# A change to a kernel

A Trainium2 kernel in raw Bass. Each change is traced through the code before it is run; then its result is given, and at the end why.

## The inputs

From the reference program:

~~~python
kernel_name = 'mk_seq_preln_d1_jaxref_r4_d73c2d'
_drawn_inputs = setup_inputs
def setup_inputs(seed: int=0):
    np.random.seed(seed)
    _w = jnp.asarray
    def _L0_attn_setup():
        import jax, jax.numpy as jnp
        import numpy as np
        D_MODEL = 256
        NUM_HEADS = 16
        B, S = (1, 1024)
        key = jax.random.key(seed)
        kx, kq, kk, kv, ko = jax.random.split(key, 5)
        std = (1.0 / D_MODEL) ** 0.5
        def trunc(k):
            return std * jax.random.truncated_normal(k, -3.0, 3.0, (D_MODEL, D_MODEL), dtype=jnp.float32)
        return {'x': jax.random.normal(kx, (B, S, D_MODEL), dtype=jnp.float32), 'W_Q': trunc(kq), 'W_K': trunc(kk), 'W_V': trunc(kv), 'W_O': trunc(ko)}
    _L0_attn_in = _L0_attn_setup()
    def _L0_ffn_setup():
        import jax, jax.numpy as jnp
        import numpy as np
        HIDDEN = 256
        MOE_FF = 128
        SHARED_FF = 704
        NUM_EXPERTS = 16
        TOP_K = 2
        NORM_TOPK = True
        key = jax.random.key(seed)
        ks = jax.random.split(key, 8)
        s = 0.02
        return {'layer_input': jax.random.normal(ks[0], (1, 512, HIDDEN), dtype=jnp.float32), 'gate_w': jax.random.normal(ks[1], (NUM_EXPERTS, HIDDEN), dtype=jnp.float32) * s, 'w_gate_up': jax.random.normal(ks[2], (NUM_EXPERTS, HIDDEN, 2 * MOE_FF), dtype=jnp.float32) * s, 'w_down': jax.random.normal(ks[3], (NUM_EXPERTS, MOE_FF, HIDDEN), dtype=jnp.float32) * s, 'shared_w_gate': jax.random.normal(ks[4], (SHARED_FF, HIDDEN), dtype=jnp.float32) * s, 'shared_w_up': jax.random.normal(ks[5], (SHARED_FF, HIDDEN), dtype=jnp.float32) * s, 'shared_w_down': jax.random.normal(ks[6], (HIDDEN, SHARED_FF), dtype=jnp.float32) * s, 'shared_gate_w': jax.random.normal(ks[7], (1, HIDDEN), dtype=jnp.float32) * s}
    _L0_ffn_in = _L0_ffn_setup()
    _d = {'L0_attn_x': _L0_attn_in['x'], 'L0_attn_W_Q': _L0_attn_in['W_Q'], 'L0_attn_W_K': _L0_attn_in['W_K'], 'L0_attn_W_V': _L0_attn_in['W_V'], 'L0_attn_W_O': _L0_attn_in['W_O'], 'L0_ffn_gate_w': _L0_ffn_in['gate_w'], 'L0_ffn_w_gate_up': _L0_ffn_in['w_gate_up'], 'L0_ffn_w_down': _L0_ffn_in['w_down'], 'L0_ffn_shared_w_gate': _L0_ffn_in['shared_w_gate'], 'L0_ffn_shared_w_up': _L0_ffn_in['shared_w_up'], 'L0_ffn_shared_w_down': _L0_ffn_in['shared_w_down'], 'L0_ffn_shared_gate_w': _L0_ffn_in['shared_gate_w']}
    _x0 = _d['L0_attn_x']
    _d['L0_attn_x'] = jax.random.normal(jax.random.fold_in(jax.random.key(seed), 1), (8, 512, 256), dtype=_x0.dtype)
    del _x0
    return _d
def setup_inputs(seed=0):
    import zlib
    import numpy as np
    out = dict(_drawn_inputs(seed))
    spreads = {}
    factors = {'L0_ffn_gate_w': 7.261,
     'L0_ffn_w_gate_up': 6.734,
     'L0_ffn_w_down': 6.73,
     'L0_ffn_shared_w_gate': 4.117,
     'L0_ffn_shared_w_up': 4.06,
     'L0_ffn_shared_w_down': 4.078,
     'L0_ffn_shared_gate_w': 8.0}
    for name, (base, spread) in spreads.items():
        noise = np.random.default_rng([zlib.crc32(name.encode()), seed]).standard_normal(out[name].shape)
        drawn = base * np.exp(spread * noise) if base else spread * noise
        out[name] = jnp.asarray(drawn.astype(out[name].dtype))
    for name, factor in factors.items():
        out[name] = (out[name] * factor).astype(out[name].dtype)
    return out
~~~

## The kernel

This version passes the check below. Parts that the changes do not touch are left out, as marked.

~~~python
import concourse.bass as bass
from concourse import mybir
from contextlib import ExitStack
P = 128
B, S, D = 8, 512, 256
H, DH = 16, 16
DK = D // P
TB = S // P
NT = B * TB
HU = 8
GH = 4
UNITS = H // HU
GROUPS = HU // GH
STRIP = P // GH
E = 16
# ... lines 16 to 27 left out
def block_of(head, kt):
    slot, half = divmod(head, HALVES)
# ... lines 30 to 54 left out
def steps_of_batch(it):
    before, this, after = it >= 1, it < B, it + 1 < B
    def only(condition, *steps):
        return list(steps) if condition else []
    old, new = it - 1, it + 1
    steps = only(before, ("PV", (old, 1)))
    steps += phase_steps(it, 0, this, before, {(0, 1): only(before, ("oT", (old, 1))),
# ... lines 62 to 64 left out
                                               (1, 3): only(before, ("PV", (old, 2)))})
    steps += only(before, ("PV", (old, 3))) + only(this, ("mT", (it, 0)))
    steps += only(after, ("Q", (new, 1))) + only(before, ("oT", (old, 2)), ("oT", (old, 3))) + only(after, ("K", (new, 1)))
    steps += phase_steps(it, 1, this, this, {(0, 1): only(before, ("oTT", (old, 0)), ("oTT", (old, 1))),
                                             (0, 3): only(before, ("O", (old, 0)), ("O", (old, 1)), ("moments_x1", old)),
                                             (1, 0): only(after, ("V", (new, 0))) + only(it == B - 1, ("W", 0)),
                                             (1, 1): only(after, ("V", (new, 1))),
                                             (1, 2): only(it + 2 < B, ("moments_x", it + 2)) + only(it == B - 1, ("W", 1)),
                                             (1, 3): only(this, ("PV", (it, 0)))})
    steps += only(it == B - 1, ("W", 2), ("W", 3)) + only(it >= 2, ("R", old - 1))
    steps += only(before, ("x2T", (old, 0)), ("x2T", (old, 1))) + only(this, ("oT", (it, 0)), ("mT", (it, 1)))
    steps += only(before, ("L", (old, 0)), ("L", (old, 1)))
    steps += only(it == B, ("W", 4), ("W", 5), ("R", old))
# ... lines 78 to 84 left out
class Schedule:
    def __init__(self):
        self.batches = [START_STEPS] + [steps_of_batch(it) for it in range(B + 1)]
# ... lines 88 to 120 left out
        self.engine, self.sem, self.n = engine, sem, 0
# ... lines 122 to 139 left out
def build_attention(nc, ctx, ident, stacks, projected, w_lo, x, wq, wk, wv, wo, gates, shared_up, shared_down, logits_all, top, index,
# ... lines 141 to 147 left out
    def sem(name):
        return ctx.enter_context(nc.semaphore(name))
    w_hi = sb("w_hi", [P, 4, DK, D], f32r)
# ... lines 151 to 154 left out
    zeros = sb("zeros", [P, D], f32)
    xb = sb("xb", [P, TB, D], f32)
    xn = sb("xn", [P, TB, D], f32)
# ... lines 158 to 174 left out
    wstage = probs[:, 0, 0:4 * DK * D].rearrange("p (n k d) -> p n k d", n=4, k=DK)
# ... lines 176 to 180 left out
    o_tok = sb("o_tok", [P, TB, D], f32)
    oT_hi, oT_lo = sb("oT_hi", [P, DK, S], f32r), sb("oT_lo", [P, DK, S], f32r)
    x1 = sb("x1", [P, TB, D], f32)
    xn2 = sb("xn2", [P, TB, D], f32)
# ... lines 185 to 211 left out
    x1_v = x1_dram.rearrange("(b t p) d -> b p t d", b=B, p=P)
    xn2_v = xn2_dram.rearrange("(b t p) d -> b p t d", b=B, p=P)
# ... lines 214 to 230 left out
    def _(sp):
# ... lines 232 to 253 left out
        def zero_rows(n):
            if n == 0:
                sp.wait_ge(zeros_made, 1)
            sp.dma_start(xg_dram[n * 4:(n + 1) * 4].rearrange("t p d -> p t d"), zeros[:, :].unsqueeze(1).to_broadcast([P, 4, D])).then_inc(zero_rows_out, 16)
        def shared_weights(n):
            src, hi, _ = chunks[n]
            if n == 0:
                sp.wait_ge(scores_ready, GROUPS * PAIRS * UNITS * (B - 1))
                sp.wait_ge(stack_out, 16 * WRITES_U * UNITS * B)
# ... lines 263 to 265 left out
        def body(it):
            before, this, after = it >= 1, it < B, it + 1 < B
            if it + 2 < B:
# ... lines 269 to 279 left out
            if it == B - 1:
# ... lines 281 to 293 left out
            if it == B - 1:
# ... lines 295 to 298 left out
            if it == B:
# ... lines 300 to 317 left out
        for it in range(B + 1):
            body(it)
        sp.wait_ge(x1_out, 16 * B)
        sp.wait_ge(xn2_out, 16 * B)
# ... lines 322 to 324 left out
    def _(pool):
        chain = Chain(pool, pool_chain)
        ticks = Ticks(pool, pool_ticks, lambda: pool.tensor_tensor(out=pool_scratch[:, 0:1], in0=minus_half[0:1, 0:1],
                                                                   in1=minus_half[0:1, 0:1], op=ALU.add))
        def layer_norm(n, source, target, apply=True):
            mv = mean_var[n]
            chain.step(pool.tensor_scalar(out=rstd[n][:, :], in0=mv[:, :, 1], scalar1=EPS, scalar2=None, op0=ALU.add))
# ... lines 332 to 339 left out
            for t in range(TB):
                out = pool.tensor_scalar(out=target[:, t, :], in0=source[:, t, :], scalar1=mv[:, t, 0:1],
                                         scalar2=rstd[n][:, t:t + 1], op0=ALU.subtract, op1=ALU.mult)
# ... lines 343 to 359 left out
        def norm_x1(b):
# ... lines 361 to 365 left out
            if b < B - 1:
# ... lines 367 to 391 left out
        for it in range(B + 1):
            if it + 1 < B:
# ... lines 394 to 397 left out
            if it < B:
# ... lines 399 to 401 left out
            if it == B - 1:
                shared_lower(0)
                shared_lower(1)
            if it < B:
                masks(it, 1)
            if it == B - 1:
# ... lines 408 to 469 left out
    def _(dve):
        ticks = Ticks(dve, dve_ticks, lambda: dve.memset(dve_scratch[:, :], 0.0))
        chain = Chain(dve, dve_chain)
        def normalised(n, source, target, done):
            for t in range(TB):
                out = dve.tensor_scalar(out=target[:, t, :], in0=source[:, t, :], scalar1=mean_var[n][:, t, 0:1],
                                        scalar2=rstd[n][:, t:t + 1], op0=ALU.subtract, op1=ALU.mult)
            out.then_inc(done, 1)
# ... lines 478 to 485 left out
        def lower(kind, which, hi_part, lo_part, scale=1.0):
            dve.wait_ge(hi_done, plan.upto("hi", kind, which))
            dve.scalar_tensor_tensor(out=lo_part, in0=ps_w[:, plan.bank(kind, which), :], scalar=scale,
                                     in1=hi_part.bitcast(f32), op0=ALU.mult, op1=ALU.subtract).then_inc(freed["dve"], 1)
        def step(kind, which):
# ... lines 491 to 508 left out
            elif kind == "oT":
# ... lines 510 to 514 left out
                dve.tensor_tensor(out=o_tok[:, :, head * DH:(head + GH) * DH].rearrange("p t (h d) -> p t h d", h=GH), in0=v[:, :, :, 0:DH],
                                  in1=inverse[:, :, :].unsqueeze(3).to_broadcast([P, TB, GH, DH]), op=ALU.mult).then_inc(freed["dve"], 1)
            elif kind == "O":
# ... lines 518 to 520 left out
                dve.tensor_tensor(out=x1[:, 2 * n:2 * n + 2, :], in0=bank.rearrange("p (t d) -> p t d", t=2),
                                  in1=x1[:, 2 * n:2 * n + 2, :], op=ALU.add).then_inc(freed["dve"], 1)
# ... lines 523 to 525 left out
            elif kind == "moments_x1":
                dve.wait_ge(freed["dve"], plan.freed("O", (which, 1))[1])
                moments(1, x1)
                if which == B - 1:
# ... lines 530 to 561 left out
    def _(pe):
# ... lines 563 to 578 left out
        def project_tokens(kind, which, parts, n):
            out = bank_for(kind, which)
            for t in (2 * which[1], 2 * which[1] + 1):
                for k in range(DK):
                    made = exact_product(pe, out[:, (t % 2) * D:(t % 2 + 1) * D], tuple(v[:, k, t * P:(t + 1) * P] for v in parts),
# ... lines 584 to 600 left out
        def score_pair(b, u, g, p):
# ... lines 602 to 604 left out
            for kt in range(TB):
                for hh in range(GH):
                    pair, col, width = block_of(hh, kt)
                    if pair == p:
                        slot, half = divmod(g * GH + hh, HALVES)
# ... lines 610 to 688 left out
            for kind, which in part:
                step(kind, which)
FF = 704
FT = (FF + P - 1) // P
FF_LAST = FF - (FT - 1) * P
F = 128
EW = DK * 2 * F + D
UP_COLS, DOWN_COLS = DK * 2 * FF, FT * D
MOE_TILES = (2 * B * S + E * (P - 1)) // P
MOE_TILES += -MOE_TILES % 4
MOE_TILES += -MOE_TILES % 8
TILE_PAIRS = MOE_TILES // 2
FOUR = 4
assert TILE_PAIRS % FOUR == 0
X_BANK, UP_BANK, H_BANK, Y_BANK = 0, 2, 4, 6
# ... lines 704 to 713 stand in the diff
    first = sum(counts[:7 * (b - FIRST) + j])
    return range(first, first + TILES_BESIDE[b][j])
def ffn_views(stacks, projected, w_lo):
    up_hi, up_lo, down_hi = stacks[:, 0:UP_COLS], stacks[:, UP_COLS:2 * UP_COLS], stacks[:, 2 * UP_COLS:2 * UP_COLS + DOWN_COLS]
    down_lo = w_lo[:, 0:3].rearrange("p n k d -> p (n k d)")
    stage, rows, others = (projected[:, a:b].bitcast(mybir.dt.float32)
                           for a, b in ((0, 2 * EW), (2 * EW, 2 * EW + TB * D), (2 * EW + TB * D, 2 * EW + 2 * TB * D)))
    return ((up_hi, up_lo), (down_hi, down_lo), stage.rearrange("p (two n) -> p two n", two=2),
            rows.rearrange("p (t d) -> p t d", t=TB), others.rearrange("p (t d) -> p t d", t=TB))
def build_ffn(nc, ctx, stacks, projected, w_lo, logits_all, top, index, slots, experts_of_four, weight, gate, x1_dram, xn2_dram, xg_dram, yg_dram, y1_dram,
              ident, experts, out):
    f32, f32r, bf16 = mybir.dt.float32, mybir.dt.float32r, mybir.dt.bfloat16
    ALU, ACT, AX = mybir.AluOpType, mybir.ActivationFunctionType, mybir.AxisListType
    def sb(name, shape, dt=f32):
        return ctx.enter_context(nc.sbuf_tensor(name, shape, dt))
    def sem(name):
        return ctx.enter_context(nc.semaphore(name))
    (up_hi, up_lo), (down_hi, down_lo), stage, xn, x1 = ffn_views(stacks, projected, w_lo)
    ex = sb("ex", [P, E, 2, EW], f32r)
    places, first = {}, 2 * EW + 2 * TB * D
    for name, size in (("iota_e", E), ("iota_t", MOE_TILES), ("index_f", NT * 2), ("args", 2 * NT), ("exps", 2 * NT), ("total", E),
                       ("tiles_f", E), ("tiles_to", E), ("tiles_from", E), ("base", E), ("slot_f", 2 * NT), ("expert_f", MOE_TILES)):
        places[name] = projected[:, first:first + size].bitcast(f32)
        first += size
    iota_e, iota_t, total, tiles_f, tiles_to, tiles_from, base, expert_f = (
        places[n] for n in ("iota_e", "iota_t", "total", "tiles_f", "tiles_to", "tiles_from", "base", "expert_f"))
    index_f = places["index_f"].rearrange("p (t c) -> p t c", c=2)
    args, exps, slot_f = (places[n].rearrange("p (c t) -> p c t", c=2) for n in ("args", "exps", "slot_f"))
    earlier, ones = sb("earlier", [P, P], bf16), sb("ones", [P, P], bf16)
    both, tiles_i = sb("both", [P, NT, E], bf16), sb("tiles_i", [P, E], mybir.dt.int32)
    xT_hi = stacks[:, 2 * UP_COLS + DOWN_COLS:2 * UP_COLS + DOWN_COLS + DK * S].rearrange("p (k t) -> p k t", k=DK)
    xT_lo = sb("xT_lo_f", [P, DK, S], f32r)
    silu, h = sb("silu", [P, 2, S]), sb("h", [P, 2, S])
    h_hi, h_lo = sb("h_hi", [P, FT, S], f32r), sb("h_lo", [P, FT, S], f32r)
    xgT_hi, xgT_lo = xT_hi, xT_lo
# ... lines 749 to 755 stand in the diff
    hot = y1[:, :, :].rearrange("p t d -> p (t d)").rearrange("p (c t e) -> p c t e", c=2, t=NT)
    counted = stage[:, :, :].rearrange("p two n -> p (two n)").rearrange("p (n c) -> p n c", n=3)
    sums_of = [y1[:, :, :], stage[:, :, :].rearrange("p two n -> p (two n)")[:, 0:TB * D].rearrange("p (t d) -> p t d", t=TB), x1]
    counts, incl = (counted[:, n].rearrange("p (e t) -> p e t", e=E) for n in range(2))
    excl, one_col = incl, counted[:, 2]
    rank = x1[:, 0:2, :].rearrange("p t d -> p (t d)").rearrange("p (t e) -> p t e", t=NT)
    slot_of = rank
    passed = y1[:, :, :].rearrange("p t d -> p (t d)")[:, 0:MOE_TILES // 2 * E].rearrange("p (n e) -> p n e", e=E)
    ps = ctx.enter_context(nc.psum_tensor("ps_f", [P, 8, BANK], f32))
    stage_in, w_hi_done, w_split = [sem("stage_in0"), sem("stage_in1")], sem("w_hi_done"), sem("w_split")
    xn_in, x1_in, x1_left = sem("xn_in"), sem("x1_in_f"), sem("x1_left")
    xT_ready, xT_hi_done, xT_split = sem("xT_ready"), sem("xT_hi_done"), sem("xT_split")
    up_ready, silu_done, h_done, h_hi_done, h_split = (sem(n) for n in ("up_ready", "silu_done", "h_done", "h_hi_done", "h_split"))
    down_ready, y_done = sem("down_ready"), sem("y_done")
    rows_in, scattered = [sem("rows_in0"), sem("rows_in1")], [sem("scattered0"), sem("scattered1")]
    moe_in, moe_out = ([sem(f"moe_{name}{n}") for n in range(FOUR)] for name in ("in", "out"))
    m_xT, m_xT_hi, m_xT_split = sem("m_xT"), sem("m_xT_hi"), sem("m_xT_split")
# ... lines 773 to 784 stand in the diff
    xg_pairs, yg_pairs = (v.rearrange("(q t) p d -> q p t d", t=2) for v in (xg_dram, yg_dram))
    SCATTERS = 2 * TB * 16
    def item(view, n):
        return view[n] if isinstance(n, int) else view[bass.ds(n, 1)].squeeze(0)
    def two_halves(ahead, first_half, between, second_half):
# ... lines 790 to 796 stand in the diff
        four_pairs(0, True)
        with engine.Fori(FOUR, TILE_PAIRS - 2 * FOUR + 1, FOUR) as q:
            four_pairs(q, True)
        four_pairs(TILE_PAIRS - FOUR, False)
    def expert(e, part, lo, hi):
        return ex[:, e, part, lo:hi] if isinstance(e, int) else ex[:, bass.ds(e, 1), part, lo:hi].rearrange("p o n -> p (o n)")
    def width(j):
        return P if j < FT - 1 else FF_LAST
    block = ctx.enter_context(nc.Block())
    @block.sync
    def _(sp):
        def load_xn(b):
            sp.dma_start(xn[:, :, :], item(xn2_v, b)).then_inc(xn_in, 16)
        def load_x1(b):
            sp.wait_ge(x1_left, 16 * b)
            sp.dma_start(x1[:, :, :], item(x1_v, b)).then_inc(x1_in, 16)
        def load_next_xn(b, more):
            if more:
                sp.wait_ge(xT_ready, DK * (b + 1))
                load_xn(b + 1)
        def rows_of(b):
            if b >= 2:
                sp.wait_ge(scattered[b % 2], SCATTERS * (b // 2))
            sp.dma_start(srow[:, b % 2], xn2_v[b]).then_inc(rows_in[b % 2], 16)
        def first_half(b, more):
            load_next_xn(b, more)
# ... lines 823 to 825 left out
            for e in range(EXPERTS_FROM[b], EXPERTS_FROM[b + 1]):
# ... lines 827 to 829 left out
                if e % 2 and e // 2 < B - 2:
                    rows_of(e // 2 + 2)
            sp.wait_ge(y_done, TB * (b + 1))
            sp.dma_start(item(y1_v, b), x1[:, :, :]).then_inc(x1_left, 16)
        def load_pair(q, n):
            if not (isinstance(q, int) and q < FOUR):
                sp.wait_ge(m_xT, q - (FOUR - 1))
            sp.dma_start(xg[:, n], item(xg_pairs, q)).then_inc(moe_in[n], 16)
        def store_pair(q, n):
            sp.wait_ge(m_y, q + 1)
            sp.dma_start(item(yg_pairs, q), y_e[n]).then_inc(moe_out[n], 16)
        def four_pairs(q, more):
            for n in range(FOUR):
                if more:
                    load_pair(q + FOUR + n, n)
                if n >= 1:
                    store_pair(q + n - 1, n - 1)
            store_pair(q + FOUR - 1, FOUR - 1)
        def tiles():
            for par in range(2):
# ... lines 850 to 868 stand in the diff
                    old, t = divmod(m, TB)
# ... lines 870 to 876 stand in the diff
                sp.dma_start(item(y1_v, b), x1[:, :, :]).then_inc(x1_left, 16)
            else:
                sp.wait_ge(both_added, NT)
                sp.dma_start(item(out_v, b), x1[:, :, :]).then_inc(x1_left, 16)
        for b in range(2):
            rows_of(b)
        two_halves(lambda b: None, first_half, tiles, second_half)
        for n in range(2):
            sp.wait_ge(result_out[n], 16 * ((B - n) // 2))
        sp.wait_ge(x1_left, 16 * B)
    @block.gpsimd
    def _(pool):
        xg_rows, yg_rows = (v.rearrange("n p d -> (n p) d") for v in (xg_dram, yg_dram))
        pool.iota(iota_e[:, :], pattern=[[1, E]], base=0, channel_multiplier=0, allow_small_or_imprecise_dtypes=True).then_inc(consts_done, 1)
# ... lines 891 to 895 left out
                           pattern=[[1, P]], channel_multiplier=-1).then_inc(consts_done, 1)
        pool.memset(one_col, 1.0).then_inc(consts_done, 1)
        pool.wait_ge(slots_ready, 1)
        for n in range(NT):
            b, t = divmod(n, TB)
            if t == 0:
                pool.wait_ge(rows_in[b % 2], 16 * (b // 2 + 1))
            for c in range(2):
                pool.indirect_dma_start(out=xg_rows, out_offset=bass.IndirectOffsetOnAxis(ap=slots[:, c, n:n + 1], axis=0),
                                        in_=srow[:, b % 2, t, :], in_offset=None).then_inc(scattered[b % 2], 16)
        for par in range(2):
            pool.wait_ge(scattered[par], SCATTERS * PARITY)
        for n in range(FOUR):
            pool.wait_ge(moe_out[n], 4 * TILE_PAIRS)
# ... lines 910 to 923 stand in the diff
            for j in range(FT + 1):
                n = b * FT + j
                if j < FT:
                    act.wait_ge(up_ready, n + 1)
                    act.wait_ge(h_done, n - 1 if j else n)
                    act.activation(silu[0:width(j), j % 2, :], ps[0:width(j), 2 + 2 * (j % 2), :], ACT.Silu).then_inc(silu_done, 1)
                if j > 0:
                    act.wait_ge(h_done, n)
                    if j == 1:
                        act.wait_ge(down_ready, b * 2)
                    act.activation(h_hi[0:width(j - 1), j - 1, :], h[0:width(j - 1), (j - 1) % 2, :], ACT.Copy).then_inc(h_hi_done, 1)
                if beside and j >= 1:
                    beside(j - 1)
            if more:
                split_xT(b + 1)
        def first_half(b, more):
            def split_expert(i):
                e = EXPERTS_FROM[b] + i
                if e < EXPERTS_FROM[b + 1]:
                    act.wait_ge(stage_in[e % 2], 8 * (e - e % 2) + 16)
                    act.activation(expert(e, 0, 0, EW), stage[:, e % 2, :], ACT.Copy).then_inc(w_hi_done, 1)
            shared(b, more, split_expert)
        def split_x(q, n):
            act.wait_ge(m_xT, q + 1)
            act.activation(xgT_hi[:, n % 2, :], ps[:, X_BANK + n % 2, :], ACT.Copy).then_inc(m_xT_hi, 1)
# ... lines 949 to 956 left out
        def result(q, n):
            act.wait_ge(m_down, q + 1)
            if not (isinstance(q, int) and q < FOUR):
                act.wait_ge(moe_out[n], 4 * (q - n))
            act.activation(y_e[n], ps[:, Y_BANK + n % 2, :].rearrange("p (t d) -> p t d", t=2), ACT.Copy).then_inc(m_y, 1)
        def four_pairs(q, more):
            silu_pair(q, 0)
            split_x(q + 2, 2)
            silu_pair(q + 1, 1)
            split_h(q, 0)
            split_x(q + 3, 3)
            silu_pair(q + 2, 2)
            split_h(q + 1, 1)
            result(q, 0)
            silu_pair(q + 3, 3)
# ... lines 972 to 982 stand in the diff
            for par in range(2):
                split_x(par, par)
            fours_loop(act, four_pairs)
        act.wait_ge(args_ready, 2)
        act.activation(exps[:, :, :], args[:, :, :], ACT.Exp).then_inc(exps_ready, 1)
        two_halves(split_xT, first_half, tiles, shared)
    @block.vector
    def _(dve):
        chain = Chain(dve, routing_steps)
        def do(instruction):
            chain.step(instruction)
            chain.wait()
        def exponents():
            dve.tensor_tensor(out=args[:, 0, :], in0=top[:, :, 1], in1=top[:, :, 0], op=ALU.subtract).then_inc(args_ready, 1)
            dve.tensor_scalar(out=args[:, 1, :], in0=logits_all[:, :, E], scalar1=-1.0, scalar2=None, op0=ALU.mult).then_inc(args_ready, 1)
        def choices():
            do(dve.tensor_copy(index_f[:, :, :], index[:, :, 0:2]))
            dve.wait_ge(consts_done, 5)
            for c in range(2):
                chain.step(dve.tensor_tensor(out=hot[:, c], in0=iota_e[:, :].unsqueeze(1).to_broadcast([P, NT, E]),
                                             in1=index_f[:, :, c].unsqueeze(2).to_broadcast([P, NT, E]), op=ALU.is_equal))
            chain.wait()
            dve.tensor_tensor(out=both[:, :, :], in0=hot[:, 0], in1=hot[:, 1], op=ALU.add).then_inc(choices_ready, 1)
        def weights():
            dve.wait_ge(exps_ready, 1)
            do(dve.tensor_scalar(out=args[:, :, :], in0=exps[:, :, :], scalar1=1.0, scalar2=None, op0=ALU.add))
            do(dve.reciprocal(args[:, :, :], args[:, :, :]))
            chain.step(dve.tensor_copy(weight[:, 0, :], args[:, 0, :]))
            chain.step(dve.tensor_tensor(out=weight[:, 1, :], in0=exps[:, 0, :], in1=args[:, 0, :], op=ALU.mult))
            chain.step(dve.tensor_copy(gate[:, :], args[:, 1, :]))
        def places_in_expert():
            dve.wait_ge(counts_ready, 1)
            chain.step(dve.tensor_copy(rank, ps[:, RANK_BANK, :].rearrange("p (t e) -> p t e", t=NT)))
            dve.tensor_copy(counts, ps[:, COUNT_BANK, :].rearrange("p (t e) -> p e t", t=NT)).then_inc(counts_left, 1)
            dve.wait_ge(counts_left, 1)
            chain.wait()
        def sums():
            flat = lambda v: v.rearrange("p e t -> p (e t)")
            do(dve.tensor_tensor_scan(flat(incl), one_col, flat(counts), 0.0, ALU.mult, ALU.add))
        def differences():
            chain.step(dve.tensor_tensor(out=excl, in0=incl, in1=counts, op=ALU.subtract))
            do(dve.tensor_reduce(out=total[:, :], in_=counts, axis=AX.X, op=ALU.add))
        def tiles_of_experts():
            do(dve.tensor_scalar(out=tiles_i[:, :], in0=total[:, :], scalar1=float(P - 1), scalar2=None, op0=ALU.add))
            do(dve.tensor_scalar(out=tiles_i[:, :], in0=tiles_i[:, :], scalar1=P.bit_length() - 1, scalar2=None, op0=ALU.arith_shift_right))
            do(dve.tensor_copy(tiles_f[:, :], tiles_i[:, :]))
            do(dve.tensor_tensor_scan(tiles_to[:, :], one_col[:, 0:E], tiles_f[:, :], 0.0, ALU.mult, ALU.add))
            do(dve.tensor_tensor(out=tiles_from[:, :], in0=tiles_to[:, :], in1=tiles_f[:, :], op=ALU.subtract))
            do(dve.scalar_tensor_tensor(out=base[:, :], in0=tiles_from[:, :], scalar=float(P), in1=excl[:, :, 0], op0=ALU.mult, op1=ALU.subtract))
        def slots_of_tokens():
            do(dve.tensor_tensor(out=excl, in0=excl, in1=base[:, :].unsqueeze(2).to_broadcast([P, E, NT]), op=ALU.add))
            do(dve.tensor_tensor(out=slot_of, in0=rank, in1=excl.rearrange("p e t -> p t e"), op=ALU.add))
        def chosen_slots():
            for c in range(2):
                chain.step(dve.tensor_tensor(out=hot[:, c], in0=hot[:, c], in1=slot_of, op=ALU.mult))
        def slots_as_numbers():
            chain.wait()
            for c in range(2):
                chain.step(dve.tensor_reduce(out=slot_f[:, c, :], in_=hot[:, c], axis=AX.X, op=ALU.add))
            chain.wait()
            dve.tensor_copy(slots[:, :, :], slot_f[:, :, :]).then_inc(slots_ready, 1)
        def experts_of_tiles():
            some = MOE_TILES // 2
            for first in (0, some):
                do(dve.tensor_tensor(out=passed, in0=iota_t[:, first:first + some].unsqueeze(2).to_broadcast([P, some, E]),
                                     in1=tiles_to[:, :].unsqueeze(1).to_broadcast([P, some, E]), op=ALU.is_ge))
                do(dve.tensor_reduce(out=expert_f[:, first:first + some], in_=passed, axis=AX.X, op=ALU.add))
            do(dve.tensor_scalar(out=expert_f[:, :], in0=expert_f[:, :], scalar1=float(E - 1), scalar2=None, op0=ALU.min))
            four = expert_f[:, :].rearrange("p (n four) -> p n four", four=4)
# ... lines 1052 to 1059 stand in the diff
            if j == 0:
                places_in_expert()
            elif j == 1:
                sums()
            elif j == 2:
                differences()
            elif j == 3:
                tiles_of_experts()
            elif j == 4:
                slots_of_tokens()
            elif j == 5:
                chosen_slots()
            elif j == 6:
                slots_as_numbers()
        def shared(b, more, beside):
            for j in range(FT + 1):
                n = b * FT + j
                if j < FT:
                    dve.wait_ge(silu_done, n + 1)
                    for done in (h_hi_done, h_split):
                        dve.wait_ge(done, n - 1 if j else n)
                    up = ps[:, 3 + 2 * (j % 2), :] if j < FT - 1 else ps[FF_LAST:P, 2 + 2 * (j % 2), :]
                    dve.tensor_tensor(out=h[0:width(j), j % 2, :], in0=up, in1=silu[0:width(j), j % 2, :], op=ALU.mult).then_inc(h_done, 1)
                if j > 0:
                    dve.wait_ge(h_hi_done, n)
                    dve.tensor_tensor(out=h_lo[0:width(j - 1), j - 1, :], in0=h[0:width(j - 1), (j - 1) % 2, :],
                                      in1=h_hi[0:width(j - 1), j - 1, :].bitcast(f32), op=ALU.subtract).then_inc(h_split, 1)
                if j >= 1:
                    beside(j - 1)
                if b == 0:
                    routing(j)
            if b == 0:
                weights()
                experts_of_tiles()
            if more:
                split_xT(b + 1)
            beside(FT)
            dve.wait_ge(x1_in, 16 * (b + 1))
            for t in range(TB):
                dve.wait_ge(down_ready, b * 2 + (t // 2 + 1))
# ... lines 1100 to 1108 stand in the diff
        def add_second(m):
            dve.wait_ge(first_added, m + 1)
            add_rows(1, m, both_added)
        def first_half(b, more):
            def split_expert(i):
                e = EXPERTS_FROM[b] + i
                if e < EXPERTS_FROM[b + 1]:
                    dve.wait_ge(w_hi_done, e + 1)
                    dve.tensor_tensor(out=expert(e, 1, 0, EW), in0=stage[:, e % 2, :], in1=expert(e, 0, 0, EW).bitcast(f32),
                                      op=ALU.subtract).then_inc(w_split, 1)
            shared(b, more, split_expert)
        def lower_x(q, n):
            dve.wait_ge(m_xT_hi, q + 1)
            dve.tensor_tensor(out=xgT_lo[:, n % 2, :], in0=ps[:, X_BANK + n % 2, :], in1=xgT_hi[:, n % 2, :].bitcast(f32), op=ALU.subtract)\
               .then_inc(m_xT_split, 1)
        def product(q, n):
# ... lines 1125 to 1127 left out
            dve.tensor_tensor(out=h_e[:, n % 2], in0=ps[:, UP_BANK + n % 2, :].rearrange("p (t f) -> p t f", t=2)[:, :, F:2 * F],
                              in1=silu_e[:, n % 2], op=ALU.mult).then_inc(m_h, 1)
        def lower_h(q, n):
            dve.wait_ge(m_hT_hi, q + 1)
            dve.tensor_tensor(out=hT_lo[:, n % 2, :], in0=ps[:, H_BANK + n % 2, 0:2 * P], in1=hT_hi[:, n % 2, :].bitcast(f32),
                              op=ALU.subtract).then_inc(m_hT_split, 1)
        def four_pairs(q, more):
            product(q, 0)
            lower_x(q + 2, 2)
            product(q + 1, 1)
            lower_h(q, 0)
            lower_x(q + 3, 3)
            product(q + 2, 2)
            lower_h(q + 1, 1)
            product(q + 3, 3)
            lower_h(q + 2, 2)
            lower_h(q + 3, 3)
# ... lines 1145 to 1150 stand in the diff
            fours_loop(dve, four_pairs)
        def second_half(b, more):
            def add_old(j):
# ... lines 1154 to 1160 stand in the diff
            if not more:
                dve.wait_ge(y_done, TB * B)
                for m in range(NT - TB, NT):
                    add_first(m)
                for m in range(NT - TB, NT):
                    add_second(m)
        def start(b):
            if b == 0:
                exponents()
            split_xT(b)
            if b == 0:
                choices()
# ... lines 1173 to 1183 stand in the diff
        def ranks():
            pe.wait_ge(consts_done, 5)
            pe.wait_ge(choices_ready, 1)
            flat = both[:, :, :].rearrange("p t e -> p (t e)")
            pe.matmul(ps[:, RANK_BANK, :], earlier[:, :], flat, start=True, stop=True)
            pe.matmul(ps[:, COUNT_BANK, :], ones[:, :], flat, start=True, stop=True).then_inc(counts_ready, 1)
        def shared(b, more):
            pe.wait_ge(xT_split, (b + 1) * DK)
            for j in range(FT):
                pe.wait_ge(h_done, b * FT + max(j - 1, 0))
                for i in range(2 if j < FT - 1 else 1):
                    col = (2 * j + i) * P
                    for k in range(DK):
                        at = slice(k * 2 * FF + col, k * 2 * FF + col + P)
                        last = exact_product(pe, ps[:, 2 + 2 * (j % 2) + i, :], (up_hi[:, at], up_lo[:, at]), (xT_hi[:, k, :], xT_lo[:, k, :]),
                                             start=k == 0, stop=k == DK - 1)
                last.then_inc(up_ready, 1)
                if b == 0 and j == 0:
                    ranks()
            if b == 0:
                pe.wait_ge(counts_left, 1)
                pe.wait_ge(routing_steps, RANK_READ)
# ... lines 1206 to 1211 stand in the diff
                    last = exact_product(pe, ps[:, 6 + t // 2, (t % 2) * D:(t % 2 + 1) * D],
                                         tuple(v[0:width(j), j, t * P:(t + 1) * P] for v in (h_hi, h_lo)),
                                         tuple(v[0:width(j), j * D:(j + 1) * D] for v in (down_hi, down_lo)),
                                         start=j == 0 and t % 2 == 0, stop=j == FT - 1 and t % 2 == 1)
                    if j == FT - 1 and t % 2:
                        last.then_inc(down_ready, 1)
        def experts_of(q):
            four = pe.value_load(experts_of_four[0:1, bass.ds(q, 1)], min_val=0, max_val=E ** 4 - 1)
            return [[four % E, (four // E) % E], [(four // E ** 2) % E, four // E ** 3]]
        def transpose_x(q, n):
            if isinstance(q, int):
                pe.wait_ge(moe_in[n], 16 * (q // FOUR + 1))
            else:
                pe.wait_ge(moe_in[n], 4 * (q - n) + 16)
            if not is_number(q, 0, 1):
                pe.wait_ge(m_xT_split, q - 1)
            for i in range(2 * DK):
                t, k = divmod(i, DK)
                last = pe.transpose(ps[:, X_BANK + n % 2, i * P:(i + 1) * P], xg[:, n, t, k * P:(k + 1) * P], ident[:, :])
            last.then_inc(m_xT, 1)
        def gate_and_up(q, n, chosen):
            pe.wait_ge(m_xT_split, q + 1)
            for i in range(2 * DK):
                t, k = divmod(i, DK)
# ... lines 1236 to 1245 left out
        def project_down(q, n, chosen):
            pe.wait_ge(m_hT_split, q + 1)
            if not is_number(q, 0, 1):
                pe.wait_ge(m_y, q - 1)
            for t in range(2):
                last = exact_product(pe, ps[:, Y_BANK + n % 2, t * D:(t + 1) * D],
                                     tuple(v[:, n % 2, t * P:(t + 1) * P] for v in (hT_hi, hT_lo)),
                                     tuple(expert(chosen[t], part, DK * 2 * F, EW) for part in range(2)), start=True, stop=True)
            last.then_inc(m_down, 1)
        def four_pairs(q, more):
            chosen = experts_of(q)
            gate_and_up(q, 0, chosen[0])
            transpose_x(q + 2, 2)
            gate_and_up(q + 1, 1, chosen[1])
            transpose_h(q, 0)
            transpose_x(q + 3, 3)
            others = experts_of(q + 2)
            gate_and_up(q + 2, 2, others[0])
            transpose_h(q + 1, 1)
            project_down(q, 0, chosen[0])
            gate_and_up(q + 3, 3, others[1])
# ... lines 1267 to 1277 stand in the diff
            for par in range(2):
                transpose_x(par, par)
            pe.wait_ge(h_done, FIRST * FT)
            pe.wait_ge(y_done, FIRST * TB)
# ... lines 1282 to 1291 stand in the diff
    dram = lambda name, shape: nc.dram_tensor(name, shape, f32).ap()
    x1_dram, xn2_dram, y1_dram = (dram(n, [B * S, D]) for n in ("x1_dram", "xn2_dram", "y1_dram"))
    qk_dram = dram("qk_dram", [UNITS, 2, P, SLOTS_U, S])
    xg_dram, yg_dram = (dram(n, [MOE_TILES, P, D]) for n in ("xg_dram", "yg_dram"))
    with ExitStack() as whole:
        sb = lambda name, shape, dt: whole.enter_context(nc.sbuf_tensor(name, shape, dt))
        logits_all = sb("logits_all", [P, NT, LOGITS], f32)
        slots, experts_of_four = sb("slots", [P, 2, NT], i32), sb("experts_of_four", [P, TILE_PAIRS], i32)
        weight, gate = sb("weight", [P, 2, NT], f32), sb("gate", [P, NT], f32)
        ident = sb("ident", [P, P], f32)
        top, index = sb("top", [P, NT, 8], f32), sb("index", [P, NT, 8], mybir.dt.uint32)
        stacks, projected = sb("stacks", [P, 2 * UNITS * SLOTS_U * S], mybir.dt.float32r), sb("projected", [P, UNITS * 4 * S], mybir.dt.float32r)
        w_lo = sb("w_lo", [P, 4, DK, D], mybir.dt.float32r)
        with ExitStack() as ctx:
            build_attention(nc, ctx, ident, stacks, projected, w_lo, x, wq, wk, wv, wo, gates, shared_up, shared_down, logits_all, top, index,
                            qk_dram, x1_dram, xn2_dram, xg_dram)
        with ExitStack() as ctx:
            build_ffn(nc, ctx, stacks, projected, w_lo, logits_all, top, index, slots, experts_of_four, weight, gate, x1_dram, xn2_dram, xg_dram, yg_dram, y1_dram,
                      ident, experts, out)
def kernel(L0_attn_x, L0_attn_W_Q, L0_attn_W_K, L0_attn_W_V, L0_attn_W_O, L0_ffn_gate_w, L0_ffn_w_gate_up, L0_ffn_w_down,
# ... lines 1312 to 1323 left out
    down = np.zeros((FT * P, D), np.float32)
    down[:FF] = np.asarray(L0_ffn_shared_w_down).T
    shared_down = np.ascontiguousarray(down.reshape(FT, P, D).transpose(1, 0, 2)).reshape(P, -1)
# ... lines 1327 to 1332 left out
    out = nc.dram_tensor("out", (B, S, D), mybir.dt.float32, kind="ExternalOutput").ap()
# ... lines 1334 to 1336 left out
~~~

## The check

Each version is built for the chip and then run in the instruction-level simulator with its race detector on. The run must end, and the outputs must be finite and agree with the reference within bounds. A version can fail by a data race, a semaphore race, a deadlock, NaN or inf, wrong values, a read of memory that it has not written, or a refusal by the build. The simulator fills memory that was never written with NaN and refuses most reads of bytes that still belong to an earlier tile.

## Change 1, to the kernel above

~~~diff
--- before.py
+++ after.py
@@ -704,10 +704,10 @@
 RANK_BANK, COUNT_BANK = 6, 7
 RANK_READ = 4
 SLOTS = MOE_TILES * P
-FIRST = 5
+FIRST = 4
 PARITY = B // 2
-EXPERTS_FROM = [0, 0, 4, 8, 12, 16]
-TILES_BESIDE = {5: (0, 1, 1, 1, 1, 1, 3), 6: (1, 1, 1, 1, 1, 2, 3), 7: (1, 1, 1, 2, 2, 2, 1)}
+EXPERTS_FROM = [0, 0, 5, 10, 16]
+TILES_BESIDE = {4: (0, 1, 1, 1, 1, 1, 2), 5: (1, 1, 1, 1, 1, 1, 1), 6: (1, 1, 1, 1, 1, 1, 1), 7: (1, 1, 1, 1, 1, 1, 1)}
 assert sum(sum(v) for v in TILES_BESIDE.values()) == NT - TB
 def tiles_beside(b, j):
     counts = [n for batch in range(FIRST, B) for n in TILES_BESIDE[batch]]
@@ -749,7 +749,9 @@
     hT_hi, hT_lo = (v[:, 0:2, 0:2 * P] for v in (h_hi, h_lo))
     silu_e, h_e = (v[:, :, 0:2 * F].rearrange("p two (t f) -> p two t f", t=2) for v in (silu, h))
     srow = sb("srow", [P, 2, TB, D])
-    back = srow[:, :, :, :].rearrange("p a (t c) d -> p (a t) c d", c=2)
+    spent = ex[:, :, :, :].bitcast(f32).rearrange("p e two n -> p (e two n)")
+    back = spent[:, 0:2 * NT * D].rearrange("p (m c d) -> p m c d", m=NT, c=2)
+    loaded = spent[:, 2 * NT * D:2 * NT * D + (B - 1) * TB * D].rearrange("p (b t d) -> p b t d", b=B - 1, t=TB)
     y1 = sb("y1", [P, TB, D])
     xg = srow[:, :, :, :].rearrange("p a (two t) d -> p (a two) t d", two=2)
     y_e = [v[:, 2 * n:2 * n + 2, :] for v in (x1, y1) for n in range(2)]
@@ -773,12 +775,12 @@
     m_up, m_silu, m_h = sem("m_up"), sem("m_silu"), sem("m_h")
     m_hT, m_hT_hi, m_hT_split = sem("m_hT"), sem("m_hT_hi"), sem("m_hT_split")
     m_down, m_y = sem("m_down"), sem("m_y")
-    gathered = [sem(f"gathered{n}") for n in range(4)]
+    gathered = [sem(f"gathered{n}") for n in range(TB)]
     consts_done, consts_raw, args_ready, exps_ready = sem("consts_done"), sem("consts_raw"), sem("args_ready"), sem("exps_ready")
     choices_ready, counts_ready, counts_left = sem("choices_ready"), sem("counts_ready"), sem("counts_left")
     routing_steps, slots_ready, routed = sem("routing_steps"), sem("slots_ready"), sem("routed")
     first_added, both_added = sem("first_added"), sem("both_added")
-    y1_in, result_out = ([sem(f"{name}{n}") for n in range(2)] for name in ("y1_in", "result_out"))
+    result_out, y1_in = [sem(f"result_out{n}") for n in range(2)], [sem(f"y1_in{b}") for b in range(B - 1)]
     rows = lambda d: d.rearrange("(b t p) d -> b p t d", p=P, t=TB)
     x1_v, xn2_v, y1_v = rows(x1_dram), rows(xn2_dram), rows(y1_dram)
     out_v = out.rearrange("b (t p) d -> b p t d", p=P)
@@ -790,7 +792,8 @@
         for start, end, half in ((0, FIRST, first_half), (FIRST, B, second_half)):
             if start:
                 between()
-            ahead(start)
+            if start == 0:
+                ahead(start)
             for b in range(start, end):
                 half(b, b < end - 1)
     def fours_loop(engine, four_pairs):
@@ -850,19 +853,21 @@
                 sp.wait_ge(scattered[par], SCATTERS * PARITY)
             for n in range(FOUR):
                 load_pair(n, n)
+            sp.wait_ge(xT_ready, DK * FIRST)
+            load_xn(FIRST)
             fours_loop(sp, four_pairs)
-            load_xn(FIRST)
             for n in range(FOUR):
                 sp.wait_ge(moe_out[n], 4 * TILE_PAIRS)
-            load_y1(0)
-            load_y1(1)
         def load_y1(b):
             sp.wait_ge(x1_left, 16 * (b + 1))
-            if b >= 2:
-                sp.wait_ge(result_out[b % 2], 16 * (b // 2))
-            sp.dma_start(sums_of[b % 2], item(y1_v, b)).then_inc(y1_in[b % 2], 16)
+            sp.dma_start(loaded[:, b], item(y1_v, b)).then_inc(y1_in[b], 16)
         def second_half(b, more):
             load_x1(b)
+            if b == FIRST:
+                load_y1(0)
+                load_y1(1)
+            else:
+                load_y1(b - 1)
             load_next_xn(b, more)
             for j in range(FT + 1):
                 for m in tiles_beside(b, j):
@@ -870,7 +875,7 @@
                     if t == TB - 1:
                         sp.wait_ge(both_added, m + 1)
                         sp.dma_start(item(out_v, old), sums_of[old % 2]).then_inc(result_out[old % 2], 16)
-                        if old + 2 < B - 1:
+                        if old + 2 < FIRST:
                             load_y1(old + 2)
             if more:
                 sp.wait_ge(y_done, TB * (b + 1))
@@ -910,14 +915,14 @@
         pool.wait_ge(m_xT, TILE_PAIRS)
         for m in range(NT):
             if m >= TB:
-                pool.wait_ge(both_added, m - TB + 1)
+                pool.wait_ge(gathered[m % TB], 32 * (m // TB))
             for c in range(2):
-                pool.indirect_dma_start(out=back[:, m % TB, c, :], out_offset=None, in_=yg_rows,
+                pool.indirect_dma_start(out=back[:, m, c, :], out_offset=None, in_=yg_rows,
                                         in_offset=bass.IndirectOffsetOnAxis(ap=slots[:, c, m:m + 1], axis=0)).then_inc(gathered[m % TB], 16)
     @block.scalar
     def _(act):
-        def split_xT(b):
-            for k in range(DK):
+        def split_xT(b, ks=range(DK)):
+            for k in ks:
                 act.wait_ge(xT_ready, b * DK + (k + 1))
                 act.activation(xT_hi[:, k, :], ps[:, k, :], ACT.Copy).then_inc(xT_hi_done, 1)
         def shared(b, more, beside=None):
@@ -972,11 +977,9 @@
             split_h(q + 2, 2)
             result(q + 1, 1)
             split_h(q + 3, 3)
-            if more:
-                split_x(q + 4, 0)
+            split_x(q + 4, 0) if more else split_xT(FIRST, [0])
             result(q + 2, 2)
-            if more:
-                split_x(q + 5, 1)
+            split_x(q + 5, 1) if more else split_xT(FIRST, [1])
             result(q + 3, 3)
         def tiles():
             act.wait_ge(x1_left, 16 * FIRST)
@@ -1052,8 +1055,8 @@
             for n in range(1, 4):
                 do(dve.scalar_tensor_tensor(out=four[:, :, 0], in0=four[:, :, n], scalar=float(E ** n), in1=four[:, :, 0], op0=ALU.mult, op1=ALU.add))
             dve.tensor_copy(experts_of_four[:, 0:TILE_PAIRS:2], four[:, :, 0]).then_inc(routed, 1)
-        def split_xT(b):
-            for k in range(DK):
+        def split_xT(b, ks=range(DK)):
+            for k in ks:
                 dve.wait_ge(xT_hi_done, b * DK + (k + 1))
                 dve.tensor_tensor(out=xT_lo[:, k, :], in0=ps[:, k, :], in1=xT_hi[:, k, :].bitcast(f32), op=ALU.subtract).then_inc(xT_split, 1)
         def routing(j):
@@ -1100,9 +1103,10 @@
                 dve.scalar_tensor_tensor(out=x1[:, t, :], in0=ps[:, 6 + t // 2, (t % 2) * D:(t % 2 + 1) * D],
                                          scalar=gate[:, bass.ds(b * TB + t, 1)], in1=x1[:, t, :], op0=ALU.mult, op1=ALU.add).then_inc(y_done, 1)
         def add_rows(c, m, done):
-            buffer = sums_of[m // TB % 2 if m // TB < B - 1 else 2]
-            dve.scalar_tensor_tensor(out=buffer[:, m % TB, :], in0=back[:, m % TB, c, :], scalar=weight[:, c, bass.ds(m, 1)],
-                                     in1=buffer[:, m % TB, :], op0=ALU.mult, op1=ALU.add).then_inc(done, 1)
+            b, t = divmod(m, TB)
+            total = sums_of[b % 2 if b < B - 1 else 2][:, t, :]
+            dve.scalar_tensor_tensor(out=total, in0=back[:, m, c, :], scalar=weight[:, c, bass.ds(m, 1)],
+                                     in1=total if c or b == B - 1 else loaded[:, b, t, :], op0=ALU.mult, op1=ALU.add).then_inc(done, 1)
         def add_first(m):
             dve.wait_ge(gathered[m % TB], 32 * (m // TB + 1))
             add_rows(0, m, first_added)
@@ -1145,6 +1149,8 @@
             if more:
                 lower_x(q + 4, 0)
                 lower_x(q + 5, 1)
+            else:
+                split_xT(FIRST)
         def tiles():
             for par in range(2):
                 lower_x(par, par)
@@ -1154,7 +1160,9 @@
                 for m in tiles_beside(b, j):
                     old, t = divmod(m, TB)
                     if t == 0:
-                        dve.wait_ge(y1_in[old % 2], 16 * (old // 2 + 1))
+                        dve.wait_ge(y1_in[old], 16)
+                        if old >= 2:
+                            dve.wait_ge(result_out[old % 2], 16 * (old // 2))
                     add_first(m)
                     add_second(m)
             shared(b, more, add_old)
@@ -1173,11 +1181,13 @@
         two_halves(start, first_half, tiles, second_half)
     @block.tensor
     def _(pe):
-        def transpose_xn(b):
+        def transpose_xn(b, ks=range(DK)):
             if not is_number(b, 0):
                 pe.wait_ge(xn_in, 16 * b)
             pe.wait_ge(xT_split, b * DK)
-            for k in range(DK):
+            for k in ks:
+                if b == FIRST:
+                    pe.wait_ge(m_xT_split, TILE_PAIRS - DK + k + 1)
                 for t in range(TB):
                     last = pe.transpose(ps[:, k, t * P:(t + 1) * P], xn[:, t, k * P:(k + 1) * P], ident[:, :])
                 last.then_inc(xT_ready, 1)
@@ -1206,6 +1216,8 @@
             if more:
                 transpose_xn(b + 1)
             pe.wait_ge(y_done, b * TB)
+            if b == FIRST:
+                pe.wait_ge(m_y, TILE_PAIRS)
             for j in range(FT):
                 pe.wait_ge(h_split, b * FT + j + 1)
                 for t in range(TB):
@@ -1267,11 +1279,9 @@
             transpose_h(q + 2, 2)
             project_down(q + 1, 1, chosen[1])
             transpose_h(q + 3, 3)
-            if more:
-                transpose_x(q + 4, 0)
+            transpose_x(q + 4, 0) if more else transpose_xn(FIRST, [0])
             project_down(q + 2, 2, others[0])
-            if more:
-                transpose_x(q + 5, 1)
+            transpose_x(q + 5, 1) if more else transpose_xn(FIRST, [1])
             project_down(q + 3, 3, others[1])
         def tiles():
             pe.wait_ge(xT_split, FIRST * DK)
@@ -1282,10 +1292,8 @@
             pe.wait_ge(w_split, E)
             pe.wait_ge(routed, 1)
             fours_loop(pe, four_pairs)
-            pe.wait_ge(m_xT_split, TILE_PAIRS)
             pe.wait_ge(m_h, TILE_PAIRS)
             pe.wait_ge(m_hT_split, TILE_PAIRS)
-            pe.wait_ge(m_y, TILE_PAIRS)
         two_halves(transpose_xn, shared, tiles, shared)
 def block_program(nc, x, wq, wk, wv, wo, gates, shared_up, shared_down, experts, out):
     f32, i32 = mybir.dt.float32, mybir.dt.int32
~~~

### Trace

1. The diff in order.
 - Constants: `FIRST` 5 to 4, new `EXPERTS_FROM`, new `TILES_BESIDE`.
 - `back` moves from `srow` into `ex` viewed as f32; `loaded` is new, also in `ex`.
 - Semaphores: `gathered` stays at four; `y1_in` becomes one per batch, seven in all.
 - `two_halves` calls `ahead` only for start 0.
 - SP: `load_xn(FIRST)` moves before the pair loop; `load_y1` targets `loaded[:, b]` and loses its `result_out` wait.
 - Pool: gathers wait on `gathered` instead of `both_added`, and write `back[:, m, c]`.
 - ACT, DVE, PE: the last `four_pairs` does the `FIRST` split or transpose (banks 0 and 1).
 - DVE: `add_rows` takes `loaded` for c=0; `add_old` waits on `y1_in[old]` and `result_out`.
 - PE: the `m_xT_split` wait moves into `transpose_xn`, the `m_y` wait into `shared`.

2. Constants. FT is 6, NT 32, TB 4. Each row of `TILES_BESIDE` has seven entries: 0+1+1+1+1+1+2=7, and three rows of 7. The sum 28 equals NT-TB, so the assert holds. Batch 4 takes m 0..6, batch 5 takes 7..13, batch 6 takes 14..20, batch 7 takes 21..27. Experts: batch 1 takes 0..4, batch 2 takes 5..9, batch 3 takes 10..15. ACT calls `beside(j - 1)` for i=0..5, so six experts fit; DVE's extra i=6 gives e=16, not below 16. `rows_of(e // 2 + 2)` fires at e=1,3,..,11, giving rows 2..7 once each. The lines around the stage loads are left out; their visible conditions index by e only.

3. Space in `ex`. EW is 512+256=768, so one partition holds 16·2·768=24576 floats. `back` takes 2·32·256=16384 and `loaded` 7·4·256=7168, together 23552. The views fit and are disjoint. Nothing is newly allocated.

4. Can a gather or a y1 load overwrite weights still read by PE? Pool waits `moe_out[n] >= 4 * TILE_PAIRS` for every n, which is TILE_PAIRS/4 stores of 16 each. Each store follows `m_y`, which follows `m_down` of that pair, and all expert matmuls precede or are that product. SP waits on the same four counts before `load_y1`. The DVE and ACT writes to `ex` were ordered before PE by `w_split`. That overlap is closed.

5. SP moves `load_xn(FIRST)` early. It waits `xT_ready >= DK * FIRST` = 8, so PE has read batch 3 from `xn`. `xn` takes no part in the pair loop: `xg` is in `srow`, `y_e` in `x1` and `y1`. Counts: loads for batches 1, 2, 3 give 48, and batch 4 gives 64, which is what `pe.wait_ge(xn_in, 16 * b)` asks. Batch 0 adds nothing to `xn_in` and PE skips its wait.

6. PE's last group, q=TILE_PAIRS-4. Is bank 0 free for `transpose_xn(FIRST, [0])`? Its last user is pair q+2, and k=0 waits `m_xT_split >= TILE_PAIRS - 1`, i.e. pair TILE_PAIRS-2 lowered by DVE, after ACT's copy. k=1 waits TILE_PAIRS, pair q+3 in bank 1. Both banks are free when written.

7. Are `xT_hi`/`xT_lo` still read when rewritten? ACT writes k=0 after `xT_ready >= 9`, raised by transposes that PE issues after `gate_and_up(q + 2)`; k=1 follows `gate_and_up(q + 3)`. The Trainium skill's tensor engine page states that MATMULs start and complete in program order, so those reads are over. DVE writes `xT_lo` after `xT_hi_done` 9 and 10.

8. Can the tail of the pair loop lock? PE needs for [0]: xn (SP issued it before its loop) and `lower_x(q + 3, 3)`, which DVE does early. ACT has done `split_h(q + 3, 3)` before waiting for 9. PE's `project_down(q + 2)` needs `m_y` q+1 and DVE `lower_h(q + 2)`, both earlier in their queues. `project_down(q + 3)` needs `m_y` q+2, which is `result(q + 1)`, also earlier. DVE puts `split_xT(FIRST)` last, behind everything PE needs. No cycle.

9. Skipped `ahead(FIRST)`: ACT and PE did k=0 and k=1, DVE both, SP's was empty. Then `shared(FIRST)` waits `xT_split` 10. Banks 2 and 3 are guarded by `m_h`, banks 4 and 5 by `m_hT_split`. Banks 6 and 7, read by ACT's `result`, are first written in the down loop, after `pe.wait_ge(m_y, TILE_PAIRS)` for b=4. `transpose_xn(5)` in between touches only banks 0 and 1, after `xT_split` 10. The moved wait still precedes the first write it guards. `h_hi`, shared with `hT_hi`, is rewritten only after `up_ready`, issued behind the last `project_down`.

10. y1 loads. b=4 issues 0 and 1; m=3 issues 2; m=7 issues 3; b=5, 6, 7 issue 4, 5, 6. All seven are loaded. Batch 5 needs the attention: its m=20 falls in b=6, where `load_y1(5)` comes at the start after `x1_left >= 96`, SP's own store at the end of b=5. Batch 3's m=12 comes at j=5 of b=5; its load follows m=7 at j=0. Batch 6, m=24..27, is loaded at the start of b=7. The `x1_left` wait orders every DRAM read after its write.

11. Reuse of the sums. With `loaded` as input, writing `total` starts at c=0 of t=0. DVE waits `result_out[old % 2]`: old=2 for 16, old=4 for 32, old=6 for 48, and old=3, 5 for 16, 32. Stores 0, 2, 4 and 1, 3 supply these, one outstanding per semaphore. t=1..3 follow in order. For old=0 and 1 the former contents of `y1` were stored by SP before `moe_out` filled; `stage` was last read by the DVE instructions that raise `w_split`, for which PE waits before the pair loop, and by ACT before `w_hi_done`. c=1 reads `total` after `first_added`. Final SP waits 64 and 48 match four and three stores.

12. Gathers. Pool waits `gathered[m % TB] >= 32 * (m // TB)` before adding 32 more, so DVE's 32·(m//TB+1) can be met only by both copies of that m. For m=4 the wait is 32; for m=31 it is 224, and DVE waits 256. `back` has a slot per m, so dropping `both_added` removes no needed protection.

13. Batch 7: `add_rows` picks `total` = x1 on both passes after `y_done` 32, and `loaded[:, 7]` is never indexed. Operands are f32 SBUF views over all 128 partitions, legal for VectorE and DMA. Five extra semaphores are small against the 256 on the core, of which some are reserved.

14. Forecast: no fault found. The riskiest access is PE's early transpose into banks 0 and 1 with ACT's rewrite of `xT_hi`; it is closed by `pe.wait_ge(m_xT_split, TILE_PAIRS - DK + k + 1)` and PE order. Residual doubt lies in the unprinted stage-load lines.

Verdict before the run: it passes the check (chance of passing: 88 in 100).

### Result

The version passed the check.

## Why change 1 passed

A near version deadlocked:

~~~text
DeadlockException: Deadlock detected!
simulate(): machine quiescent with 41 timeline(s) still parked — deadlock:
  core 0 I-12122: parked on SemWait { wait: SyncWait { sync_type: semaphore, id: 157, ant_name: Some("h_split"), wait_mode: sem_ge_imm, wait_value: Some(47), wait_reg: None }, receive_overhead_ns: 29 }
  core 0 I-12140
~~~

From that version to this one:

~~~diff
--- before.py
+++ after.py
@@ -867,4 +867,6 @@
                 load_y1(0)
                 load_y1(1)
+            else:
+                load_y1(b - 1)
             load_next_xn(b, more)
             for j in range(FT + 1):
@@ -874,5 +876,5 @@
                         sp.wait_ge(both_added, m + 1)
                         sp.dma_start(item(out_v, old), sums_of[old % 2]).then_inc(result_out[old % 2], 16)
-                        if old + 2 < B - 1:
+                        if old + 2 < FIRST:
                             load_y1(old + 2)
             if more:
~~~

The weakest place is where SP reads back `y1_v`. `load_y1(b)` waits `x1_left` >= 16·(b + 1). For a batch of the second half, SP itself issues that store at the end of `second_half(b, more)`, so the load must stand after it in SP's queue. The line that keeps this right is `load_y1(b - 1)` under `else:`, with `if old + 2 < FIRST:` limiting the inner loads to batches 2 and 3. Batches 4, 5 and 6 load at the start of `second_half` 5, 6 and 7, needing 80, 96 and 112, whose stores are already issued.

The near version used `if old + 2 < B - 1:`. After m=19 (old=4, t=3), inside b=6, it calls `load_y1(6)`, which waits for 112. The store that raises 112 comes later in the same queue, so SP stops. In b=7, DVE reaches m=24 through `beside(3)` at j=4 and waits for `y1_in[6]`, having raised `h_split` to 42+4=46. PE, at j=4 of b=7, waits for 7·6+4+1=47, exactly the parked `h_split` value in the message. The SP and DVE waits are not in the printed part of the message; they follow from the code. The rule is in the code: an in-order queue cannot wait for its own later instruction.

On a chip. No chip run of this version is shown, and a pass in the simulator leaves that open.

The trace in hindsight. The forecast was right. Step 10 decided it: it lists `load_y1` as 0, 1 in b=4, 2 after m=3, 3 after m=7, then 4, 5, 6 in b=5, 6, 7, and places the batch 5 load behind "SP's own store at the end of b=5". All those counts hold. It gives the `x1_left` value only for batch 5; the near version's fatal load was batch 6, needing `x1_left` 112. Step 8 looks for cycles in the pair loop only, so the deadlock argument for SP's second half rests on step 10. One detail of step 8 is false: `transpose_xn(FIRST, [0])` waits for `m_xT_split` at TILE_PAIRS - 1, which is `lower_x(q + 2, 2)`, as step 6 has it; `lower_x(q + 3, 3)` is what [1] needs. Both stand early in DVE's queue, so the conclusion holds. Step 2 leaned on the left-out stage loads and step 14 kept that doubt; the pass settles it for the simulator only.

To carry over. When a change moves where a queue reloads data that the same queue stores, run the loop and check for each batch, the last ones above all, that the store behind the awaited semaphore value is issued earlier in that queue than the wait.
